# A change to a kernel

A Trainium2 kernel in raw Bass. Each change is traced through the code before it is run; then its result is given, and at the end why.

## The inputs

The reference program's inputs, by name, type and shape:

~~~text
x: float32 [8, 1, 224, 224]
L0_tok_W: float32 [256, 49]
L0_tok_b: float32 [256]
L0_tok_pos: float32 [1, 1024, 256]
L0_attn_w_qkv: float32 [768, 256]
L0_attn_b_qkv: float32 [768]
L0_attn_w_proj: float32 [256, 256]
L0_attn_b_proj: float32 [256]
L0_attn_scale: float32 []
L0_attn_riem_scale: float32 []
L0_attn_grassman_scale: float32 []
L0_attn_bn_gamma: float32 [24]
L0_attn_bn_beta: float32 [24]
L0_attn_bn_mean: float32 [24]
L0_attn_bn_var: float32 [24]
L0_attn_conv_w: float32 [8, 24]
L0_attn_conv_b: float32 [8]
L0_ffn_gamma: float32 [256]
L0_ffn_beta: float32 [256]
L0_ffn_Wr: float32 [256, 8]
L0_ffn_br: float32 [8]
L0_ffn_W1: float32 [8, 256, 512]
L0_ffn_b1: float32 [8, 512]
L0_ffn_W2: float32 [8, 512, 256]
L0_ffn_b2: float32 [8, 256]
~~~

## The kernel

This version passes the check below. Parts that the changes do not touch are left out, as marked.

~~~python
from contextlib import ExitStack
import concourse.bass as bass
from concourse import mybir
F32 = mybir.dt.float32
F16 = mybir.dt.float16
ALU = mybir.AluOpType
ACT = mybir.ActivationFunctionType
AX_X = mybir.AxisListType.X
ds = bass.ds
P = 128
B = 8
N = 1024
C = 256
H = 8
HD = C // H
NT = N // P
TILES = B * NT
CK = C // P
PD = 49
E = 8
F = 512
# ... lines 22 to 29 stand in the diff
    def __init__(self, sem, per=1, credit=0):
        self.sem, self.per, self.credit = sem, per, credit
    def start(self, eng):
        eng.sem_inc(self.sem, self.per * self.credit)
    def done(self, t):
        return (t + (1 + self.credit)) * self.per
    def freed(self, t, depth):
        assert depth <= self.credit
        return (t + (1 + self.credit - depth)) * self.per
class Maker:
    def __init__(self, nc, ctx, prefix):
        self.nc, self.ctx, self.prefix = nc, ctx, prefix
    def sb(self, name, shape, dt=F32):
        return self.ctx.enter_context(self.nc.sbuf_tensor(f"{self.prefix}_{name}", shape, dt))
    def ps(self, name, shape, dt=F32):
        return self.ctx.enter_context(self.nc.psum_tensor(f"{self.prefix}_{name}", shape, dt))
    def count(self, name, per=1, credit=0):
        return Count(self.ctx.enter_context(self.nc.semaphore(f"{self.prefix}_{name}")), per, credit)
def embed_and_project(nc, a, dr, hs):
    with ExitStack() as ctx:
# ... lines 50 to 81 left out
        weights = m.count("weights", 16 * 6)
# ... lines 83 to 111 left out
        block = ctx.enter_context(nc.Block())
# ... lines 113 to 119 left out
        def load_patches(eng, b, half):
            c = slice(half * N // 2, (half + 1) * N // 2)
            eng.dma_start(pat[:, c], a["pat"][b if isinstance(b, int) else ds(b, 1), :, c]).then_inc(pat_in[half].sem, 16)
        @block.sync
        def _(sp):
            load_patches(sp, 0, 0)
            load_patches(sp, 0, 1)
            sp.dma_start(tok_w[:], a["tok_w"]).then_inc(weights.sem, 16)
            sp.dma_start(pos_b[:], a["pos"]).then_inc(weights.sem, 16)
            sp.dma_start(tok_b[:], a["tok_b"]).then_inc(weights.sem, 16)
            sp.dma_start(w_qkv[:], a["w_qkv"]).then_inc(weights.sem, 16)
            sp.dma_start(b_qkv[:], a["b_qkv"]).then_inc(weights.sem, 16)
# ... lines 132 to 162 left out
        def _(pool):
            nc.gpsimd.memset(mhalf[:], -0.5).then_inc(half_ready.sem, 1)
            nc.gpsimd.memset(eps[:], EPS).then_inc(half_ready.sem, 1)
            pool.wait_ge(half_ready.sem, 2)
            with pool.Fori(0, TILES // 4) as quad:
                for t in range(4):
                    T = quad * 4 + t
                    pool.wait_ge(mv_done.sem, mv_done.done(T))
                    nc.gpsimd.tensor_tensor(veps[:, t:t + 1], mv[:, t, 1:2], eps[:], ALU.add).then_inc(ve_done.sem, 1)
                    pool.wait_ge(ve_done.sem, ve_done.done(T))
                    nc.gpsimd.tensor_tensor(rstd[:, t:t + 1], veps[:, t:t + 1], mhalf[:], ALU.pow).then_inc(rstd_done.sem, 1)
        @block.scalar
        def _(act):
# ... lines 176 to 189 left out
            def body(b, first, last):
                for t in range(NT):
                    if t in (0, 4) and not last:
                        act.wait_ge(tok_mm.sem, tok_mm.done(b * NT + t + 3))
                        load_patches(act, b + 1, t // 4)
                    if t < NT - 1 or not last:
                        z_t(*at(b, t + 1))
                    if t or not first:
                        qk_t(*at(b, t - 1))
                    if t == 0:
                        act.wait_ge(qk_done.sem, qk_done.done(b * NT))
                        act.wait_ge(top_store.sem, top_store.freed(b, 1))
                        nc.scalar.copy(top[:], qk[0:HD, 0, :]).then_inc(top_done.sem, 1)
# ... lines 203 to 206 left out
        def _(dve):
# ... lines 208 to 255 left out
            def body(b, first, last):
                for t in range(NT):
                    tail(*at(b, t))
                    if t < NT - 1 or not last:
                        z_low(*at(b, t + 1))
                    if t < NT - 2 or not last:
                        normed(*at(b, t + 2))
                    if t < NT - 3 or not last:
                        head(*at(b, t + 3))
                    if t or not first:
                        low_part(*at(b, t - 1))
# ... lines 267 to 275 left out
        def _(pe):
# ... lines 277 to 315 left out
            def body(b, first, last):
                for t in range(NT):
                    qkv(*at(b, t))
                    if t < NT - 1 or not last:
                        z_t(*at(b, t + 1))
                    if t or not first:
                        grams(*at(b, t - 1))
                    if t < NT - 4 or not last:
                        tokens(*at(b, t + 4))
# ... lines 325 to 330 left out
def orthonormal_operands(nc, a, dr):
    with ExitStack() as ctx:
# ... lines 333 to 349 left out
        rden = m.sb("rden", [P, HD])
# ... lines 351 to 357 left out
        ps = [m.ps(f"ps{k}", [P, 512]) for k in range(4)]
# ... lines 359 to 369 left out
        rden_done = m.count("rden_done")
        w_done = m.count("w_done")
        ot_done = m.count("ot_done")
# ... lines 373 to 379 left out
        rh_done = m.count("rh_done")
        rl_done = m.count("rl_done")
        mm = m.count("mm", credit=16)
# ... lines 383 to 385 left out
        block = ctx.enter_context(nc.Block())
        @block.sync
        def _(sp):
# ... lines 389 to 429 left out
        def _(pool):
# ... lines 431 to 455 left out
        def _(dve):
            lo_o.start(dve)
            dve.wait_ge(loaded.sem, loaded.done(0))
            for step in range(HD + LAG):
# ... lines 460 to 470 left out
                if n > 0:
                    dve.wait_ge(piv_done.sem, j + 1)
                    nc.vector.reciprocal(rpiv[:, j:j + 1], piv[:, j:j + 1]).then_inc(rpiv_done.sem, 1)
# ... lines 474 to 478 left out
                if n > 0:
                    dve.wait_ge(rpiv_done.sem, j + 1)
                    nc.vector.tensor_scalar(lcol[:, j, j + 1:HD], g[:, j, j + 1:HD], rpiv[:, j:j + 1], None,
                                            ALU.mult).then_inc(col_done.sem, 1)
                if i >= 0 and k > 0:
                    dve.wait_ge(rbeta_done.sem, i + 1)
                    nc.vector.scalar_tensor_tensor(den[:, i:i + 1], rbeta[:, i:i + 1], piv[:, i:i + 1], top[:, i, i:i + 1],
                                                   ALU.mult, ALU.subtract).then_inc(den_done.sem, 1)
                    nc.vector.scalar_tensor_tensor(w[:, 0:k], g[:, i, i + 1:HD], rbeta[:, i:i + 1], top[:, i, i + 1:HD],
                                                   ALU.mult, ALU.subtract).then_inc(w_done.sem, 1)
                if n > 0:
                    dve.wait_ge(col_done.sem, j + 1)
                    og = outer_g[:, 0:n * n].rearrange("p (i k) -> p i k", i=n)
                    nc.vector.tensor_tensor(og, lcol[:, j, j + 1:HD].unsqueeze(2).broadcast_to([P, n, n]),
                                            g[:, j:j + 1, j + 1:HD].broadcast_to([P, n, n]), ALU.mult).then_inc(og_done.sem, 1)
                if i >= 0 and k > 0:
                    dve.wait_ge(den_done.sem, i + 1)
                    nc.vector.reciprocal(rden[:, i:i + 1], den[:, i:i + 1]).then_inc(rden_done.sem, 1)
# ... lines 497 to 500 left out
                if i >= 0 and k > 0:
                    ot = outer_t[:, 0:k * k].rearrange("p (i k) -> p i k", i=k)
                    dve.wait_ge(rden_done.sem, i + 1)
                    dve.wait_ge(w_done.sem, i + 1)
                    nc.vector.scalar_tensor_tensor(ot, top[:, i + 1:HD, i:i + 1].broadcast_to([P, k, k]), rden[:, i:i + 1],
                                                   w[:, 0:k].unsqueeze(1).broadcast_to([P, k, k]), ALU.mult, ALU.mult
                                                   ).then_inc(ot_done.sem, 1)
                    dve.wait_ge(ot_done.sem, i + 1)
# ... lines 509 to 512 left out
            nc.vector.tensor_tensor(lt[:].rearrange("p k i -> p i k"), li[:], rbeta[:].unsqueeze(2).broadcast_to([P, HD, HD]),
                                    ALU.mult).then_inc(out_done.sem, 1)
            with dve.Fori(0, B // 2) as b2:
                for s in range(2):
                    b = b2 * 2 + s
                    dve.wait_ge(rt_in[s].sem, rt_in[s].done(b2))
                    dve.wait_ge(mm.sem, mm.done(8 * b - 1))
                    nc.vector.tensor_scalar(rt_hi[:], rt[:, s], GR, None, ALU.mult).then_inc(rh_done.sem, 1)
                    dve.wait_ge(rh_done.sem, rh_done.done(b))
                    nc.vector.scalar_tensor_tensor(rt_lo[:], rt[:, s], GR, rt_hi[:], ALU.mult, ALU.subtract
                                                   ).then_inc(rl_done.sem, 1)
# ... lines 524 to 531 left out
        def _(act):
            with act.Fori(0, B // 2) as b2:
                for s in range(2):
                    b = b2 * 2 + s
                    act.wait_ge(stores[s].sem, stores[s].freed(b2, 1))
                    for x in range(4):
                        for h in range(2):
                            act.wait_ge(mm.sem, mm.done(b * 8 + (2 * x + h)))
                            nc.scalar.copy(hi[:, s, x, h * 512:(h + 1) * 512], ps[(2 * x + h) % 4][:]).then_inc(hi_o.sem, 1)
        @block.tensor
        def _(pe):
            mm.start(pe)
            with pe.Fori(0, B // 2) as b2:
                for s in range(2):
                    b = b2 * 2 + s
                    pe.wait_ge(qt_in[s].sem, qt_in[s].done(b2))
                    pe.wait_ge(rl_done.sem, rl_done.done(b))
                    for x in range(4):
                        for h in range(2):
                            pe.wait_ge(lo_o.sem, lo_o.freed(b * 8 + (2 * x + h), 4))
                            c = slice(h * 512, (h + 1) * 512)
                            g = x % 2 * 2 + x // 2
                            for n, (r, part) in enumerate(((rt_hi, 0), (rt_hi, 1), (rt_lo, 0))):
                                last = pe.matmul(ps[(2 * x + h) % 4][:], r[:, g, :], qt[:, s, part, x, c], start=(n == 0), stop=(n == 2))
                            last.then_inc(mm.sem, 1)
def attention(nc, a, dr, hs):
    with ExitStack() as ctx:
        m = Maker(nc, ctx, "p3")
        NB = B * NT
        ident = m.sb("ident", [P, P])
        w_proj = m.sb("w_proj", [P, CK, C])
        b_proj = m.sb("b_proj", [P, 1, C])
        mix_w = m.sb("mix_w", [P, 3, H])
# ... lines 565 to 634 stand in the diff
            body(0, True, False)
            with eng.Fori(1, NB - 1) as blk:
                body(blk, False, False)
            body(NB - 1, False, True)
# ... lines 639 to 749 stand in the diff
                ins.then_inc(fold, 1)
                dve.wait_ge(fold, steps[0])
            dve.wait_ge(consts.sem, consts.done(0))
# ... lines 753 to 759 stand in the diff
            for n, w in ((2, 0), (3, 1)):
                link(nc.vector.tensor_tensor(cw[:, w], mix_w[:], coef[:, n].unsqueeze(2).broadcast_to([P, 3, H]), ALU.mult))
# ... lines 762 to 778 stand in the diff
            def shift(s, g):
                c = slice(g % 2, g % 2 + 1)
                dve.wait_ge(mx_done.sem, mx_done.done(2 * s + 1))
                nc.vector.tensor_scalar(mxc[:, c], mx[:, g % 2, 0:1], mx[:, g % 2, 1:2], const_x[:], ALU.max, ALU.add
# ... lines 783 to 927 stand in the diff
        NB = B * N // 512
        TB = 512 // P
        HT = F // P
        ident = m.sb("ident", [P, P])
        norm = m.sb("norm", [P, 2, CK])
        w_r = m.sb("w_r", [P, CK, E])
        b_r = m.sb("b_r", [P, E])
        b1 = m.sb("b1", [P, E, HT])
        b2 = m.sb("b2", [E, C])
        iota = m.sb("iota", [P, E])
        half = m.sb("half", [P, TB])
        eps = m.sb("eps", [P, TB])
# ... lines 940 to 973 left out
        consts = m.count("consts", 16 * 7)
# ... lines 975 to 980 left out
        pool_set = m.count("pool_set")
# ... lines 982 to 1005 left out
        gh_done = m.count("gh_done", credit=4)
        gl_done = m.count("gl_done", credit=4)
# ... lines 1008 to 1011 left out
        block = ctx.enter_context(nc.Block())
        def blocks(eng, body):
            with eng.Fori(0, NB - 1) as blk:
                body(blk, False)
            body(NB - 1, True)
# ... lines 1017 to 1024 left out
        def _(sp):
# ... lines 1026 to 1032 left out
            def body(blk, last):
                if not last:
                    sp.wait_ge(acc_done.sem, acc_done.done(blk * YU + (TB - 1)))
                    sp.dma_start(hc[:], hs[:, ds(blk * TB + TB, TB), :]).then_inc(hc_in.sem, 16)
                sp.wait_ge(acc_done.sem, acc_done.done(blk * YU + (YU - 1)))
                sp.dma_start(out[ds(blk * TB, TB)].rearrange("t p c -> p t c"), o[:]).then_inc(stored.sem, 16)
# ... lines 1039 to 1041 left out
        def _(pool):
# ... lines 1043 to 1080 left out
        def _(act):
            gt_done.start(act)
            gh_done.start(act)
            def scaled(blk, c):
# ... lines 1085 to 1087 left out
                nc.scalar.activation(xf[:, c, :], ps_x[:], ACT.Identity, bias=norm[:, 1, c:c + 1],
                                     scale=norm[:, 0, c:c + 1]).then_inc(xf_done.sem, 1)
# ... lines 1090 to 1095 left out
            def high_part(blk):
                act.wait_ge(xf_done.sem, xf_done.done(2 * blk + 1))
                act.wait_ge(h_mm.sem, h_mm.freed(blk * (4 * E), 1))
                nc.scalar.copy(x_hi[:], xf[:]).then_inc(x_hi_done.sem, 1)
# ... lines 1100 to 1119 left out
            def body(blk, last):
                hidden(blk, 0)
                for e in range(E):
                    if e < E - 1:
                        hidden(blk, e + 1)
                    if not last and e in steps:
                        steps[e](blk + 1)
            blocks(act, body)
        @block.vector
        def _(dve):
# ... lines 1130 to 1158 left out
            def normalised(blk):
                hold(xt_mm, xt_mm.freed(2 * blk + 1, 2))
                centred(2 * blk + 1, z, xh, xh_done)
# ... lines 1162 to 1196 left out
            def low(blk, e):
# ... lines 1198 to 1226 left out
            def body(blk, last):
# ... lines 1228 to 1243 left out
        def _(pe):
# ... lines 1245 to 1269 left out
            def hidden(blk, e):
                if not isinstance(blk, int) or blk == 0:
                    wait_parts(pe, e)
                for t in range(HT):
                    u = blk * (4 * E) + (4 * e + t)
                    pe.wait_ge(gh_done.sem, gh_done.freed(u, 4))
# ... lines 1276 to 1282 left out
            def outputs(blk, e):
                for t in range(TB):
                    u = blk * YU + (4 * (e + 1) + t)
                    pe.wait_ge(acc_done.sem, acc_done.freed(u, 2))
# ... lines 1287 to 1290 left out
                    if t == 0:
                        pe.wait_ge(gl_done.sem, gl_done.done(blk * (4 * E) + (4 * e + 3)))
# ... lines 1293 to 1299 left out
            pe.wait_ge(consts.sem, consts.done(0))
            for k in sorted(steps):
                steps[k](0)
            def body(blk, last):
                pe.wait_ge(x_lo_done.sem, x_lo_done.done(blk))
                hidden(blk, 0)
                pe.wait_ge(gt_done.sem, gt_done.done(blk))
                outputs(blk, -1)
                for e in range(E):
                    if e < E - 1:
                        hidden(blk, e + 1)
                    outputs(blk, e)
                    if not last and e in steps:
                        steps[e](blk + 1)
            blocks(pe, body)
def program(nc, a, out):
    with ExitStack() as ctx:
# ... lines 1317 to 1325 left out
        dr = {
# ... lines 1327 to 1340 left out
def kernel(**inputs):
# ... lines 1342 to 1348 left out
    laid = {
        "pat": x,
        "tok_w": i["tok_W"].T,
        "pos": i["tok_pos"].reshape(NT, P, C).transpose(1, 0, 2),
        "tok_b": rows(i["tok_b"]),
        "w_qkv": i["attn_w_qkv"].T.reshape(CK, P, 3 * C).transpose(1, 0, 2),
        "b_qkv": rows(i["attn_b_qkv"]),
        "ident": np.eye(P, dtype=np.float32),
    }
    heads = [g * 4 + pr * 2 + hp for pr in range(2) for g in range(2) for hp in range(2)]
    kinds = lambda v: np.repeat(v.reshape(3, H)[:, heads].T, GS, axis=0)
    laid |= {
        "w_proj": i["attn_w_proj"].T.reshape(CK, P, C).transpose(1, 0, 2),
        "b_proj": rows(i["attn_b_proj"]).reshape(P, 1, C),
        "mix_w": np.repeat(i["attn_conv_w"].reshape(H, 3, H)[:, :, heads].transpose(2, 1, 0), GS, axis=0),
        "bn": np.stack([kinds(i["attn_bn_" + k]) for k in ("gamma", "beta", "mean", "var")]
# ... lines 1365 to 1370 stand in the diff
        "w_r": i["ffn_Wr"].reshape(CK, P, E).transpose(1, 0, 2),
        "b_r": rows(i["ffn_br"]),
        "b1": i["ffn_b1"].reshape(E, F // P, P).transpose(2, 0, 1),
        "b2": i["ffn_b2"],
        "iota": rows(np.arange(E, dtype=np.float32)),
        "w1": i["ffn_W1"].reshape(E, CK, P, F).transpose(2, 0, 1, 3).reshape(P, E, CK * F),
        "w2": i["ffn_W2"].reshape(E, F // P, P, C).transpose(2, 0, 1, 3).reshape(P, E, F // P * C),
    }
    nc = bacc.Bacc("TRN2", target_bir_lowering=False, num_devices=1)
    arrays, aps = {}, {}
    for name, v in laid.items():
        arrays[f"in_{name}"] = np.ascontiguousarray(v)
# ... lines 1383 to 1387 left out
~~~

## The check

Each version is built for the chip and then run in the instruction-level simulator with its race detector on. The run must end, and the outputs must be finite and agree with the reference within bounds. A version can fail by a data race, a semaphore race, a deadlock, NaN or inf, wrong values, a read of memory that it has not written, or a refusal by the build. The simulator fills memory that was never written with NaN and refuses most reads of bytes that still belong to an earlier tile.

## Change 1, to the kernel above

~~~diff
--- before.py
+++ after.py
@@ -22,8 +22,9 @@
 EPS = 1e-5
 WX = 64.0
 GR = 32.0
-MX = 16.0
+MX = 128.0
 DX = 1 / 8
+GX = 1 / 128
 GS = 16
 NG = P // GS
 class Count:
@@ -565,70 +566,74 @@
         bn = m.sb("bn", [P, 5, 3])
         mask = m.sb("mask", [P, GS])
         conv_b = m.sb("conv_b", [P, 1])
+        pick = m.sb("pick", [P, CK, P])
         half = m.sb("half", [P, 3])
         eps = m.sb("eps", [P, 3])
         ones = m.sb("ones", [P, 1])
-        one = m.sb("one", [P, 1], F16)
         coef = m.sb("coef", [P, 4, 3])
         cw = m.sb("cw", [P, 2, 3, H])
         mixer = m.sb("mixer", [P, 3, H, GS])
         shifter = m.sb("shifter", [P, 3, H, GS])
         const = m.sb("const", [P, 1])
+        const_x = m.sb("const_x", [P, 1])
+        mix_h = m.sb("mix_h", [P, 3, P], F16)
+        mix_l = m.sb("mix_l", [P, 3, P], F16)
         keys = m.sb("keys", [P, 2, 4, N], F16)
         v = m.sb("v", [P, NT, C])
-        q_in = m.sb("q_in", [P, 16, P], F16)
-        q_bd = m.sb("q_bd", [P, 16, NG, 2 * GS], F16)
-        mix_h = m.sb("mix_h", [P, 2, P], F16)
-        mix_l = m.sb("mix_l", [P, 2, P], F16)
-        const_x = m.sb("const_x", [P, 1])
-        s_h = m.sb("s_h", [P, 4, 2, 512], F16)
-        s_l = m.sb("s_l", [P, 4, 2, 512], F16)
-        s_dd = m.sb("s_dd", [P, 2, 512])
-        s_gg = m.sb("s_gg", [P, 4, 512])
+        q_bd = m.sb("q_bd", [P, 16, 2, P], F16)
+        s_h = m.sb("s_h", [P, 2, 3, 2, 512], F16)
+        s_l = m.sb("s_l", [P, 2, 3, 2, 512], F16)
+        dd = m.sb("dd", [P, 2, 512])
+        gg = m.sb("gg", [P, 2, 512])
         mx = m.sb("mx", [P, 2, 2])
         mxc = m.sb("mxc", [P, 2])
         bias = m.sb("bias", [P, 2])
         p = m.sb("p", [P, 2, N])
         pt = m.sb("pt", [P, NT, H, P])
-        sums = m.sb("sums", [P, 2, 2])
-        total = m.sb("total", [P, 2])
-        rden = m.sb("rden", [P, 2])
+        sums = m.sb("sums", [P, NG])
+        rden = m.sb("rden", [P, NG])
+        spread = m.sb("spread", [P, NG, GS])
+        rd = m.sb("rd", [P, CK, P])
         ot = m.sb("ot", [P, CK, P])
         delta = m.sb("delta", [P, 1, C])
         ps_d = m.ps("ps_d", [P, 2, 512])
-        ps_g = m.ps("ps_g", [P, 512])
+        ps_g = m.ps("ps_g", [P, 2, 512])
         ps_a = m.ps("ps_a", [P, 2, 512])
         ps_t = m.ps("ps_t", [P, NT, P])
-        ps_m = m.ps("ps_m", [P, 1, 512])
-        consts = m.count("consts", 16 * 7)
+        consts = m.count("consts", 16 * 8)
         set_up = m.count("set_up")
         pool_set = m.count("pool_set")
         fold = m.ctx.enter_context(nc.semaphore("p3_fold"))
         powed = m.count("powed")
-        k_in = {(kind, mh): m.count(f"k_in_{kind}{mh}", 64) for kind in range(2) for mh in range(2)}
+        shift_mm = m.count("shift_mm")
+        k_in = [m.count(f"k_in{kind}", 16 * 4) for kind in range(2)]
         v_in = m.count("v_in", 16)
-        qn_in = m.count("qn_in", 64)
-        qb_done = m.count("qb_done", credit=2)
-        d_mm = m.count("d_mm", credit=2 * NG)
-        g_mm = m.count("g_mm", credit=2 * NG)
-        mix_mm = m.count("mix_mm", credit=4)
-        tr_mm = m.count("tr_mm", credit=2)
-        pv_mm = m.count("pv_mm", credit=2)
+        q_in = [m.count(f"q_in{hf}", 16 * 4) for hf in range(2)]
+        d_mm = m.count("d_mm")
+        g_mm = m.count("g_mm")
+        mix_mm = m.count("mix_mm")
+        tr_mm = m.count("tr_mm")
+        pv_mm = m.count("pv_mm")
+        rd_mm = m.count("rd_mm")
         pj_mm = m.count("pj_mm")
-        dh_done = m.count("dh_done", 3)
-        dl_done = m.count("dl_done", credit=2)
-        gg_done = m.count("gg_done", credit=1)
-        dd_done = m.count("dd_done", credit=2)
+        dh_done = m.count("dh_done")
+        dd_done = m.count("dd_done")
+        gg_done = m.count("gg_done")
+        gh_done = m.count("gh_done")
+        dl_done = m.count("dl_done")
+        rh_done = m.count("rh_done")
+        rl_done = m.count("rl_done")
+        gl_done = m.count("gl_done")
         mx_done = m.count("mx_done")
         mxc_done = m.count("mxc_done")
         bias_done = m.count("bias_done")
-        p_done = m.count("p_done", credit=2)
-        total_done = m.count("total_done")
-        pt_done = m.count("pt_done", credit=1)
+        p_done = m.count("p_done")
+        pt_done = m.count("pt_done")
         rden_done = m.count("rden_done")
-        pn_done = m.count("pn_done")
-        otc_done = m.count("otc_done")
-        delta_done = m.count("delta_done", credit=1)
+        spread_done = m.count("spread_done")
+        rd_done = m.count("rd_done")
+        ot_done = m.count("ot_done")
+        delta_done = m.count("delta_done")
         h_done = m.count("h_done")
         block = ctx.enter_context(nc.Block())
         def blocks(eng, body):
@@ -639,111 +644,110 @@
         @block.sync
         def _(sp):
             for tile, name in ((ident, "ident"), (w_proj, "w_proj"), (b_proj, "b_proj"), (mix_w, "mix_w"), (bn, "bn"),
-                               (mask, "mask"), (conv_b, "conv_b")):
+                               (mask, "mask"), (conv_b, "conv_b"), (pick, "pick")):
                 sp.dma_start(tile[:], a[name]).then_inc(consts.sem, 16)
-            def queries(b, nb, blk):
-                col = sp.snap(nb * P) if not isinstance(nb, int) else nb * P
-                if blk is not None:
-                    sp.wait_ge(qb_done.sem, qb_done.done(2 * blk - 1))
+            def queries(b, nb, hf):
+                col = sp.snap(nb * P + hf * 64) if not isinstance(nb, int) else nb * P + hf * 64
                 for hp in range(2):
                     for dup in range(2):
                         r = hp * 64 + dup * HD
-                        sp.dma_start(q_in[r:r + HD], dr["queries"][ds(b, 1), hp * HD:(hp + 1) * HD, :, ds(col, P)]
-                                     ).then_inc(qn_in.sem, 16)
-            with sp.Fori(0, B) as b:
-                sp.wait_ge(qb_done.sem, qb_done.done(2 * NT * b - 1))
-                queries(b, 0, None)
-                for mh in range(2):
-                    for kind, sem in ((0, d_mm), (1, g_mm)):
-                        sp.wait_ge(sem.sem, sem.done(b * (2 * NG * NT) - 2 + mh))
-                        for hp in range(2):
-                            for part in range(2):
-                                r = hp * 64 + part * HD
-                                sp.dma_start(keys[r:r + HD, kind, :, mh * 512:(mh + 1) * 512],
-                                             dr["keys"][ds(b, 1), hp * HD:(hp + 1) * HD, kind, part, :, mh * 512:(mh + 1) * 512]
-                                             ).then_inc(k_in[kind, mh].sem, 16)
+                        sp.dma_start(q_bd[r:r + HD, :, hp, hf * 64:hf * 64 + 64],
+                                     dr["queries"][ds(b, 1), hp * HD:(hp + 1) * HD, :, ds(col, 64)]
+                                     ).then_inc(q_in[hf].sem, 16)
+            def keys_of(b):
+                for kind in range(2):
+                    for hp in range(2):
+                        for part in range(2):
+                            r = hp * 64 + part * HD
+                            sp.dma_start(keys[r:r + HD, kind], dr["keys"][ds(b, 1), hp * HD:(hp + 1) * HD, kind, part]
+                                         ).then_inc(k_in[kind].sem, 16)
+            sp.wait_ge(pool_set.sem, 5)
+            queries(0, 0, 0)
+            keys_of(0)
+            queries(0, 0, 1)
+            sp.dma_start(v[:], dr["v"][ds(0, 1)]).then_inc(v_in.sem, 16)
+            def refill(b, nb, blk):
+                sp.wait_ge(g_mm.sem, g_mm.done(blk * NG - 5))
+                queries(b, nb, 0)
+                sp.wait_ge(g_mm.sem, g_mm.done(blk * NG - 1))
+                queries(b, nb, 1)
+            with sp.Fori(1, NT) as nb:
+                refill(0, nb, nb)
+            with sp.Fori(1, B) as b:
+                sp.wait_ge(g_mm.sem, g_mm.done(b * (NG * NT) - 5))
+                queries(b, 0, 0)
+                sp.wait_ge(g_mm.sem, g_mm.done(b * (NG * NT) - 1))
+                keys_of(b)
+                queries(b, 0, 1)
                 sp.wait_ge(pv_mm.sem, pv_mm.done(b * NT - 1))
                 sp.dma_start(v[:], dr["v"][ds(b, 1)]).then_inc(v_in.sem, 16)
                 with sp.Fori(1, NT) as nb:
-                    queries(b, nb, b * NT + nb)
+                    refill(b, nb, b * NT + nb)
         @block.gpsimd
         def _(pool):
-            qb_done.start(pool)
             nc.gpsimd.memset(q_bd[:], 0.0).then_inc(pool_set.sem, 1)
             nc.gpsimd.memset(half[:], -0.5).then_inc(pool_set.sem, 1)
             nc.gpsimd.memset(eps[:], EPS).then_inc(pool_set.sem, 1)
             nc.gpsimd.memset(ones[:], 1.0).then_inc(pool_set.sem, 1)
-            nc.gpsimd.memset(one[:], 1.0).then_inc(pool_set.sem, 1)
+            nc.gpsimd.memset(sums[:], 0.0).then_inc(pool_set.sem, 1)
             pool.wait_ge(pool_set.sem, 5)
             pool.wait_ge(consts.sem, consts.done(0))
             nc.gpsimd.tensor_tensor(coef[:, 0], bn[:, 3], eps[:], ALU.add).then_inc(powed.sem, 1)
             pool.wait_ge(powed.sem, 1)
             nc.gpsimd.tensor_tensor(coef[:, 1], coef[:, 0], half[:], ALU.pow).then_inc(powed.sem, 1)
-            pool.wait_ge(powed.sem, 2)
-            with pool.Fori(0, NB) as blk:
-                for hf in range(2):
-                    pool.wait_ge(qn_in.sem, qn_in.done(blk))
-                    pool.wait_ge(g_mm.sem, g_mm.freed(blk * (2 * NG) + (8 * hf + 7), 2 * NG))
-                    for hp in range(2):
-                        r = slice(hp * 64, hp * 64 + 64)
-                        src = q_in[r, :, hf * 64:hf * 64 + 64].rearrange("p x (g n) -> p x g n", g=4)
-                        last = nc.gpsimd.tensor_tensor(q_bd[r, :, 4 * hf:4 * hf + 4, hp * GS:(hp + 1) * GS], src, one[r].unsqueeze(2).unsqueeze(3).broadcast_to([64, 16, 4, GS]), ALU.mult)
-                    last.then_inc(qb_done.sem, 1)
-        @block.scalar
-        def _(act):
-            gg_done.start(act)
-            p_done.start(act)
-            def high_part(u, k):
-                act.wait_ge(d_mm.sem, d_mm.done(u))
-                act.wait_ge(mix_mm.sem, mix_mm.freed(u, 4))
-                nc.scalar.copy(s_h[:, k, 0, :], ps_d[:, k % 2, :]).then_inc(dh_done.sem, 1)
-            def squares(u, k):
-                act.wait_ge(dd_done.sem, dd_done.freed(u, 2))
-                nc.scalar.activation(s_dd[:, k % 2, :], ps_d[:, k % 2, :], ACT.Square, scale=DX).then_inc(dh_done.sem, 1)
-                nc.scalar.activation(s_h[:, k, 1, :], ps_d[:, k % 2, :], ACT.Square, scale=DX).then_inc(dh_done.sem, 1)
-            def grass(u, k):
-                act.wait_ge(g_mm.sem, g_mm.done(u))
-                act.wait_ge(mix_mm.sem, mix_mm.freed(u, 4))
-                nc.scalar.activation(s_gg[:, k, :], ps_g[:], ACT.Square).then_inc(gg_done.sem, 1)
-            def weights(s, g, mh):
-                if mh == 0:
-                    act.wait_ge(bias_done.sem, bias_done.done(s))
-                    act.wait_ge(tr_mm.sem, tr_mm.freed(s, 2))
-                nc.scalar.activation(p[:, g % 2, mh * 512:(mh + 1) * 512], ps_a[:, mh, :], ACT.Exp,
-                                     scale=1 / MX, bias=bias[:, g % 2:g % 2 + 1], accum_out=sums[:, g % 2, mh:mh + 1]
-                                     ).then_inc(p_done.sem, 1)
+            def low_parts(s, k, second):
+                pool.wait_ge(rh_done.sem, rh_done.done(s))
+                if second:
+                    pool.wait_ge(mix_mm.sem, mix_mm.done(2 * s - 3))
+                nc.gpsimd.tensor_tensor(s_l[:, k, 1], dd[:], s_h[:, k, 1], ALU.subtract).then_inc(rl_done.sem, 1)
+                pool.wait_ge(gh_done.sem, gh_done.done(s))
+                nc.gpsimd.tensor_tensor(s_l[:, k, 2], gg[:], s_h[:, k, 2], ALU.subtract).then_inc(gl_done.sem, 1)
             def body(blk, first, last):
                 for g in range(NG):
                     s = blk * NG + g
-                    more = not (last and g == NG - 1)
-                    k = 2 * ((g + 1) % 2)
-                    if more:
-                        high_part(2 * s + 2, k)
-                        squares(2 * s + 2, k)
-                        grass(2 * s + 2, k)
-                        high_part(2 * s + 3, k + 1)
-                    weights(s, g, 0)
-                    weights(s, g, 1)
-                    if more:
-                        squares(2 * s + 3, k + 1)
-                        grass(2 * s + 3, k + 1)
-                    if g == 2 and not first:
-                        outputs_t(blk - 1)
-            def outputs_t(blk):
-                act.wait_ge(pv_mm.sem, pv_mm.done(blk))
-                nc.scalar.copy(ot[:].rearrange("p c n -> p (c n)"), ps_m[:, 0, 0:CK * P]).then_inc(otc_done.sem, 1)
-            for u in range(2):
-                high_part(u, u)
-                squares(u, u)
-                grass(u, u)
+                    if not (last and g == NG - 1):
+                        low_parts(s + 1, (g + 1) % 2, g or not first)
+            low_parts(0, 0, False)
+            blocks(pool, body)
+        @block.scalar
+        def _(act):
+            def features(s, k, start, second):
+                act.wait_ge(d_mm.sem, d_mm.done(s))
+                if second:
+                    act.wait_ge(mix_mm.sem, mix_mm.done(2 * s - 3))
+                nc.scalar.copy(s_h[:, k, 0], ps_d[:]).then_inc(dh_done.sem, 1)
+                if not start:
+                    act.wait_ge(rl_done.sem, rl_done.done(s - 1))
+                nc.scalar.activation(dd[:], ps_d[:], ACT.Square, scale=DX).then_inc(dd_done.sem, 1)
+                act.wait_ge(g_mm.sem, g_mm.done(s))
+                nc.scalar.activation(s_h[:, k, 2], ps_g[:], ACT.Square, scale=GX).then_inc(gh_done.sem, 1)
+                if not start:
+                    act.wait_ge(gl_done.sem, gl_done.done(s - 1))
+                nc.scalar.activation(gg[:], ps_g[:], ACT.Square, scale=GX).then_inc(gg_done.sem, 1)
+            def weights(s, g, second, spread_of):
+                act.wait_ge(bias_done.sem, bias_done.done(s))
+                if second:
+                    act.wait_ge(tr_mm.sem, tr_mm.done(s - 2))
+                if spread_of is not None:
+                    act.wait_ge(rden_done.sem, rden_done.done(spread_of))
+                nc.scalar.activation(p[:, g % 2].rearrange("p (h n) -> p h n", h=2), ps_a[:], ACT.Exp, scale=1 / MX,
+                                     bias=bias[:, g % 2:g % 2 + 1], accum_out=sums[:, g:g + 1]).then_inc(p_done.sem, 1)
+            def denominators(blk):
+                act.wait_ge(rd_mm.sem, rd_mm.done(blk))
+                nc.scalar.copy(rd[:], ps_t[:, 4:6]).then_inc(rd_done.sem, 1)
+            def body(blk, first, last):
+                for g in range(NG):
+                    s = blk * NG + g
+                    if not (last and g == NG - 1):
+                        features(s + 1, (g + 1) % 2, False, g or not first)
+                    if g == 1 and not first:
+                        denominators(blk - 1)
+                    weights(s, g, g > 1 or not first, blk - 1 if g == 0 and not first else None)
+            features(0, 0, True, False)
             blocks(act, body)
-            outputs_t(NB - 1)
+            denominators(NB - 1)
         @block.vector
         def _(dve):
-            pt_done.start(dve)
-            delta_done.start(dve)
-            dl_done.start(dve)
-            dd_done.start(dve)
             steps = [0]
             def link(ins):
                 steps[0] += 1
@@ -753,7 +757,7 @@
             dve.wait_ge(powed.sem, 2)
             link(nc.vector.tensor_tensor(coef[:, 0], bn[:, 0], coef[:, 1], ALU.mult))
             link(nc.vector.tensor_tensor(coef[:, 2], coef[:, 0], bn[:, 4], ALU.mult))
-            for kind, by in enumerate((MX, MX / DX ** 2, MX / GR ** 4)):
+            for kind, by in enumerate((MX, MX / DX ** 2, MX / (GR ** 4 * GX ** 2))):
                 link(nc.vector.tensor_scalar(coef[:, 2, kind:kind + 1], coef[:, 2, kind:kind + 1], by, None, ALU.mult))
             link(nc.vector.tensor_tensor(coef[:, 3], bn[:, 2], coef[:, 0], ALU.mult))
             link(nc.vector.tensor_tensor(coef[:, 3], bn[:, 1], coef[:, 3], ALU.subtract))
@@ -762,17 +766,18 @@
                 for kind in range(3):
                     link(nc.vector.tensor_tensor((mixer, shifter)[w][:, kind], cw[:, w, kind].unsqueeze(2).broadcast_to([P, H, GS]),
                                                  mask[:].unsqueeze(1).broadcast_to([P, H, GS]), ALU.mult))
-            link(nc.vector.tensor_copy(mix_h[:], mixer[:, 0:2].rearrange("p k o n -> p k (o n)")))
-            nc.vector.tensor_tensor(mix_l[:], mixer[:, 0:2].rearrange("p k o n -> p k (o n)"), mix_h[:], ALU.subtract
+            link(nc.vector.tensor_copy(mix_h[:], mixer[:].rearrange("p k o n -> p k (o n)")))
+            nc.vector.tensor_tensor(mix_l[:], mixer[:].rearrange("p k o n -> p k (o n)"), mix_h[:], ALU.subtract
                                     ).then_inc(set_up.sem, 1)
-            dve.wait_ge(pv_mm.sem, 2)
-            link(nc.vector.tensor_tensor(const[:], ps_m[:, 0, 0:1], conv_b[:], ALU.add))
+            dve.wait_ge(shift_mm.sem, 1)
+            link(nc.vector.tensor_tensor(const[:], ps_t[:, 0, 0:1], conv_b[:], ALU.add))
             link(nc.vector.tensor_scalar(const_x[:], const[:], MX, None, ALU.mult))
-            def low_dots(u, k):
-                dve.wait_ge(dh_done.sem, dh_done.done(u))
-                nc.vector.tensor_tensor(s_l[:, k, 0, :], ps_d[:, k % 2, :], s_h[:, k, 0, :], ALU.subtract).then_inc(dl_done.sem, 1)
-            def low_squares(k):
-                nc.vector.tensor_tensor(s_l[:, k, 1, :], s_dd[:, k % 2, :], s_h[:, k, 1, :], ALU.subtract).then_inc(dd_done.sem, 1)
+            def low_dots(s, k):
+                dve.wait_ge(dh_done.sem, dh_done.done(s))
+                nc.vector.tensor_tensor(s_l[:, k, 0], ps_d[:], s_h[:, k, 0], ALU.subtract).then_inc(dl_done.sem, 1)
+            def high_squares(s, k):
+                dve.wait_ge(dd_done.sem, dd_done.done(s))
+                nc.vector.tensor_copy(s_h[:, k, 1], dd[:]).then_inc(rh_done.sem, 1)
             def maximum(s, g, mh):
                 dve.wait_ge(mix_mm.sem, mix_mm.done(2 * s + mh))
                 nc.vector.tensor_reduce(mx[:, g % 2, mh:mh + 1], ps_a[:, mh, :], AX_X, ALU.max).then_inc(mx_done.sem, 1)
@@ -783,145 +788,144 @@
                                         ).then_inc(mxc_done.sem, 1)
                 dve.wait_ge(mxc_done.sem, mxc_done.done(s))
                 nc.vector.tensor_scalar(bias[:, c], mxc[:, c], -1 / MX, const[:], ALU.mult, ALU.add).then_inc(bias_done.sem, 1)
-            def normalised(s, g):
-                c = slice(g % 2, g % 2 + 1)
-                dve.wait_ge(p_done.sem, p_done.done(2 * s + 1))
-                nc.vector.tensor_tensor(total[:, c], sums[:, g % 2, 0:1], sums[:, g % 2, 1:2], ALU.add).then_inc(total_done.sem, 1)
-                dve.wait_ge(total_done.sem, total_done.done(s))
-                nc.vector.reciprocal(rden[:, c], total[:, c]).then_inc(rden_done.sem, 1)
-                dve.wait_ge(rden_done.sem, rden_done.done(s))
-                nc.vector.tensor_scalar(p[:, g % 2, :], p[:, g % 2, :], rden[:, c], None, ALU.mult).then_inc(pn_done.sem, 1)
-            def weights_t(s, g, blk, first):
+            def denominators(blk, s):
+                dve.wait_ge(p_done.sem, p_done.done(s - 1))
+                nc.vector.reciprocal(rden[:], sums[:]).then_inc(rden_done.sem, 1)
+                dve.wait_ge(rden_done.sem, rden_done.done(blk))
+                nc.vector.tensor_tensor(spread[:], rden[:].unsqueeze(2).broadcast_to([P, NG, GS]),
+                                        mask[:].unsqueeze(1).broadcast_to([P, NG, GS]), ALU.mult).then_inc(spread_done.sem, 1)
+            def weights_t(s, g, blk):
                 dve.wait_ge(tr_mm.sem, tr_mm.done(s))
-                if g == 0 and not first:
+                if blk is not None:
                     dve.wait_ge(pv_mm.sem, pv_mm.done(blk - 1))
                 nc.vector.tensor_copy(pt[:, :, :, g * GS:(g + 1) * GS], ps_t[:].rearrange("p t (o n) -> p t o n", o=H)
                                       ).then_inc(pt_done.sem, 1)
+            def outputs(blk):
+                dve.wait_ge(rd_done.sem, rd_done.done(blk))
+                nc.vector.tensor_tensor(ot[:], ps_t[:, 0:2], rd[:], ALU.mult).then_inc(ot_done.sem, 1)
             def residual(blk):
                 dve.wait_ge(pj_mm.sem, pj_mm.done(blk))
-                nc.vector.tensor_tensor(delta[:], ps_m[:, :, 0:C], b_proj[:], ALU.add).then_inc(delta_done.sem, 1)
+                nc.vector.tensor_tensor(delta[:].rearrange("p a (c n) -> p (a c) n", c=CK), ps_t[:, 4:6],
+                                        b_proj[:].rearrange("p a (c n) -> p (a c) n", c=CK), ALU.add).then_inc(delta_done.sem, 1)
                 dve.wait_ge(delta_done.sem, delta_done.done(blk))
                 nc.vector.tensor_tensor(hs[:, ds(blk, 1), :], hs[:, ds(blk, 1), :], delta[:], ALU.add).then_inc(h_done.sem, 1)
             def body(blk, first, last):
                 for g in range(NG):
                     s = blk * NG + g
-                    more = not (last and g == NG - 1)
-                    k = 2 * ((g + 1) % 2)
+                    if not (last and g == NG - 1):
+                        low_dots(s + 1, (g + 1) % 2)
+                        high_squares(s + 1, (g + 1) % 2)
+                    if g == 1 and not first:
+                        outputs(blk - 1)
+                    if g == 2 and not first:
+                        residual(blk - 1)
                     maximum(s, g, 0)
-                    if g or not first:
-                        normalised(s - 1, (g - 1) % NG)
-                    if more:
-                        low_dots(2 * s + 2, k)
+                    if g == 0 and not first:
+                        denominators(blk - 1, s)
                     maximum(s, g, 1)
                     shift(s, g)
-                    if more:
-                        low_squares(k)
                     if g or not first:
-                        weights_t(s - 1, (g - 1) % NG, blk, first)
-                    if more:
-                        low_dots(2 * s + 3, k + 1)
-                        low_squares(k + 1)
-                    if g == 4 and not first:
-                        residual(blk - 1)
-            for u in range(2):
-                low_dots(u, u)
-                low_squares(u)
+                        weights_t(s - 1, (g - 1) % NG, blk if g == 1 and not first else None)
+            low_dots(0, 0)
+            high_squares(0, 0)
             blocks(dve, body)
-            normalised(NB * NG - 1, NG - 1)
-            weights_t(NB * NG - 1, NG - 1, NB - 1, False)
+            denominators(NB - 1, NB * NG)
+            weights_t(NB * NG - 1, NG - 1, None)
+            outputs(NB - 1)
             residual(NB - 1)
             dve.wait_ge(h_done.sem, h_done.done(NB - 1))
         @block.tensor
         def _(pe):
-            d_mm.start(pe)
-            g_mm.start(pe)
-            mix_mm.start(pe)
-            tr_mm.start(pe)
-            pe.sem_inc(pv_mm.sem, 1)
             pe.wait_ge(pool_set.sem, 5)
             pe.wait_ge(set_up.sem, 1)
             for kind in range(3):
-                last_mm = pe.matmul(ps_m[:, 0, 0:1], shifter[:, kind].rearrange("p o n -> p (o n)"), ones[:], start=(kind == 0),
+                last_mm = pe.matmul(ps_t[:, 0, 0:1], shifter[:, kind].rearrange("p o n -> p (o n)"), ones[:], start=(kind == 0),
                                     stop=(kind == 2))
-            last_mm.then_inc(pv_mm.sem, 1)
-            def scores(blk, g, mh, kind):
-                u = 2 * (blk * NG + g) + mh
+            last_mm.then_inc(shift_mm.sem, 1)
+            def scores(blk, g, start):
+                s = blk * NG + g
                 if g % 4 == 0:
-                    pe.wait_ge(qb_done.sem, qb_done.done(2 * blk + g // 4))
-                if g == 0:
-                    pe.wait_ge(k_in[kind, mh].sem, k_in[kind, mh].done(blk // NT))
-                if kind:
-                    pe.wait_ge(gg_done.sem, gg_done.freed(u, 1))
-                else:
-                    pe.wait_ge(dl_done.sem, dl_done.freed(u, 2))
-                ps = ps_g[:] if kind else ps_d[:, mh, :]
-                for part in range(2):
-                    for pair in range(4):
-                        last_mm = pe.matmul(ps[pair * 32:(pair + 1) * 32], q_bd[:, kind * 8 + part * 4 + pair, g, :],
-                                            keys[:, kind, pair, mh * 512:(mh + 1) * 512], start=(part == 0),
-                                            stop=(part == 1))
-                last_mm.then_inc((g_mm if kind else d_mm).sem, 1)
-            def mixed(s, g, mh):
-                u = 2 * s + mh
-                k = 2 * (g % 2) + mh
-                pe.wait_ge(p_done.sem, p_done.freed(u, 2))
-                for kind, low in enumerate((dl_done, dd_done)):
-                    pe.wait_ge(low.sem, low.done(u))
-                    pe.matmul(ps_a[:, mh, :], mix_h[:, kind], s_h[:, k, kind, :], start=(kind == 0), stop=False)
-                    pe.matmul(ps_a[:, mh, :], mix_h[:, kind], s_l[:, k, kind, :], start=False, stop=False)
-                    pe.matmul(ps_a[:, mh, :], mix_l[:, kind], s_h[:, k, kind, :], start=False, stop=False)
-                pe.wait_ge(gg_done.sem, gg_done.done(u))
-                pe.matmul(ps_a[:, mh, :], mixer[:, 2].rearrange("p o n -> p (o n)"), s_gg[:, k, :], start=False, stop=True
-                          ).then_inc(mix_mm.sem, 1)
-            def transposed(s, g):
-                pe.wait_ge(pn_done.sem, pn_done.done(s))
-                pe.wait_ge(pt_done.sem, pt_done.freed(s, 1))
+                    pe.wait_ge(q_in[g // 4].sem, q_in[g // 4].done(blk))
+                for kind, (ps, mm) in enumerate(((ps_d, d_mm), (ps_g, g_mm))):
+                    if g == 0:
+                        pe.wait_ge(k_in[kind].sem, k_in[kind].done(blk // NT))
+                    if not start:
+                        if kind:
+                            pe.wait_ge(gg_done.sem, gg_done.done(s - 1))
+                        else:
+                            pe.wait_ge(dd_done.sem, dd_done.done(s - 1))
+                            pe.wait_ge(dl_done.sem, dl_done.done(s - 1))
+                    for mh in range(2):
+                        for part in range(2):
+                            for pair in range(4):
+                                last_mm = pe.matmul(ps[pair * 32:(pair + 1) * 32, mh],
+                                                    q_bd[:, kind * 8 + part * 4 + pair, :, g * GS:(g + 1) * GS],
+                                                    keys[:, kind, pair, mh * 512:(mh + 1) * 512], start=(part == 0),
+                                                    stop=(part == 1))
+                    last_mm.then_inc(mm.sem, 1)
+            def mixed(s, k, mh, start):
+                if mh == 0 and not start:
+                    pe.wait_ge(p_done.sem, p_done.done(s - 1))
+                for kind, low in enumerate((dl_done, rl_done, gl_done)):
+                    if mh == 0:
+                        pe.wait_ge(low.sem, low.done(s))
+                    pe.matmul(ps_a[:, mh], mix_h[:, kind], s_h[:, k, kind, mh], start=(kind == 0), stop=False)
+                    pe.matmul(ps_a[:, mh], mix_l[:, kind], s_h[:, k, kind, mh], start=False, stop=False)
+                    last_mm = pe.matmul(ps_a[:, mh], mix_h[:, kind], s_l[:, k, kind, mh], start=False, stop=(kind == 2))
+                last_mm.then_inc(mix_mm.sem, 1)
+            def transposed(s, g, second, blk):
+                pe.wait_ge(p_done.sem, p_done.done(s))
+                if second:
+                    pe.wait_ge(pt_done.sem, pt_done.done(s - 1))
+                if blk is not None and g == 0:
+                    pe.wait_ge(ot_done.sem, ot_done.done(blk - 1))
+                if blk is not None and g == 1:
+                    pe.wait_ge(delta_done.sem, delta_done.done(blk - 1))
                 for t in range(NT):
                     last_mm = pe.transpose(ps_t[:, t, :], p[:, g % 2, t * P:(t + 1) * P], ident[:])
                 last_mm.then_inc(tr_mm.sem, 1)
             def weighted(blk):
                 pe.wait_ge(pt_done.sem, pt_done.done(blk * NG + NG - 1))
                 pe.wait_ge(v_in.sem, v_in.done(blk // NT))
-                pe.wait_ge(delta_done.sem, delta_done.freed(blk, 1))
                 for t in range(NT):
                     for c in range(CK):
                         for o in range(4 * c, 4 * c + 4):
                             r = o % 4 * HD
-                            last_mm = pe.matmul(ps_m[r:r + HD, 0, c * P:(c + 1) * P], v[:, t, o * HD:(o + 1) * HD], pt[:, t, o, :],
+                            last_mm = pe.matmul(ps_t[r:r + HD, c], v[:, t, o * HD:(o + 1) * HD], pt[:, t, o, :],
                                                 start=(t == 0 and c == 0), stop=(t == NT - 1), skip_group_check=True)
                 last_mm.then_inc(pv_mm.sem, 1)
-            def projected(blk):
-                pe.wait_ge(otc_done.sem, otc_done.done(blk))
+                pe.wait_ge(spread_done.sem, spread_done.done(blk))
                 for c in range(CK):
-                    last_mm = pe.matmul(ps_m[:, 0, 0:C], ot[:, c, :], w_proj[:, c, :], start=(c == 0), stop=(c == CK - 1))
+                    last_mm = pe.matmul(ps_t[:, 4 + c], pick[:, c], spread[:].rearrange("p g n -> p (g n)"), start=(c == 0),
+                                        stop=True, skip_group_check=True)
+                last_mm.then_inc(rd_mm.sem, 1)
+            def projected(blk, s):
+                pe.wait_ge(ot_done.sem, ot_done.done(blk))
+                if s is not None:
+                    pe.wait_ge(pt_done.sem, pt_done.done(s))
+                for c in range(CK):
+                    last_mm = pe.matmul(ps_t[:, 4:6], ot[:, c, :], w_proj[:, c, :], start=(c == 0), stop=(c == CK - 1))
                 last_mm.then_inc(pj_mm.sem, 1)
             def body(blk, first, last):
                 for g in range(NG):
                     s = blk * NG + g
-                    ahead = (blk, g + 1) if g < NG - 1 else (blk + 1, 0)
-                    more = not (last and g == NG - 1)
-                    mixed(s, g, 0)
+                    start = first and g == 0
+                    mixed(s, g % 2, 0, start)
+                    mixed(s, g % 2, 1, start)
+                    if not start:
+                        transposed(s - 1, (g - 1) % NG, g > 1 or not first, None if first else blk)
+                    if not (last and g >= NG - 2):
+                        scores(*((blk, g + 2) if g < NG - 2 else (blk + 1, g + 2 - NG)), False)
+                    if g == 0 and not first:
+                        weighted(blk - 1)
                     if g == 1 and not first:
-                        weighted(blk - 1)
-                    if more:
-                        scores(*ahead, 0, 0)
-                    mixed(s, g, 1)
-                    if more:
-                        scores(*ahead, 0, 1)
-                        scores(*ahead, 1, 0)
-                    if g or not first:
-                        transposed(s - 1, (g - 1) % NG)
-                    if more:
-                        scores(*ahead, 1, 1)
-                    if g == 3 and not first:
-                        projected(blk - 1)
-            for mh in range(2):
-                for kind in range(2):
-                    scores(0, 0, mh, kind)
+                        projected(blk - 1, s - 1)
+            scores(0, 0, True)
+            scores(0, 1, False)
             blocks(pe, body)
-            transposed(NB * NG - 1, NG - 1)
+            transposed(NB * NG - 1, NG - 1, True, None)
             weighted(NB - 1)
-            projected(NB - 1)
+            projected(NB - 1, None)
 def experts(nc, a, hs, out):
     with ExitStack() as ctx:
         m = Maker(nc, ctx, "p4")
@@ -1365,6 +1369,7 @@
                        + [rows(np.stack([i["attn_scale"], i["attn_riem_scale"], i["attn_grassman_scale"]]))], axis=1),
         "mask": np.tile(np.eye(GS, dtype=np.float32), (H, 1)),
         "conv_b": np.repeat(i["attn_conv_b"], GS).reshape(P, 1),
+        "pick": np.repeat(np.eye(H, dtype=np.float32).repeat(GS, axis=0), HD, axis=1).reshape(P, CK, P),
     }
     laid |= {
         "norm": np.stack([i["ffn_gamma"].reshape(CK, P).T, i["ffn_beta"].reshape(CK, P).T], axis=1),
~~~

### Trace

1. Hunks in order.
- Constants: MX becomes 128 and GX = 1/128 is new.
- Tiles: `pick`, two-deep `s_h`/`s_l` with three kinds, single `dd` and `gg`, `sums`/`rden` per group, `spread`, `rd`. `q_bd` is now filled by DMA. `ps_m` goes and `ps_g` becomes two banks.
- Counters: nearly all lose their credit. `dh_done` goes from three increments per unit to one. `gh_done`, `rl_done`, `gl_done`, `rh_done`, `rd_mm` and others are new.
- SP: `q_bd` halves, keys and v are loaded against `g_mm` and `pv_mm`.
- Pool: memsets, then `low_parts`. ACT: `features`, `weights`, `denominators`.
- DVE: set-up, `low_dots`, `high_squares`, `denominators`, `outputs`, `residual`.
- PE: `scores`, `mixed`, `transposed`, `weighted`, `projected`.
- Host: `pick` is laid out.

2. PSUM space. `ps_d`, `ps_g` and `ps_a` take two banks each. `ps_t` is 8*128*4 = 4096 B, two banks. The total is eight of eight, which fits. `ps_t` slots 0..3 lie in one bank and 4..7 in the next.

3. SBUF space. `pt` is 32 KiB, `keys` 16, `v` 8, `q_bd` 8, `s_h` and `s_l` 12 each, `dd`+`gg` 8, `p` 8. `hs`, if it is 64 tiles of 256 floats, is 64. With the small tiles this is near 180 KiB, clear of about 208.

4. Scaling. `ps_g` squared with GX carries GX², and the coefficient divides by `GR ** 4 * GX ** 2`. MX enters `coef` and `const_x` and leaves through 1/MX in `weights` and `bias`. These agree.

5. SP reloads. `refill` at blk=1 waits `g_mm.done(3)` (value 4), so groups 0..3 of block 0 have been scored. The d matmuls precede g in each `scores`, and PE matmuls complete in program order, so both kinds have read columns 0..63. `done(7)` covers the second half. At a new batch, `keys_of(b)` follows `done(b*64-1)`. v follows `pv_mm.done(b*8-1)`. `q_in` is per half with one load in flight, since the next load waits for scores that waited for the last. The zero memset is ordered by `pool_set` 5. Nothing fails here.

6. Do the three users of `ps_t` overlap? In block blk:
- PE at g=0 transposes group 7, then `weighted(blk-1)` waits `pt_done` for it and writes slots 0,1 and 4,5.
- At g=1, `transposed` waits `ot_done(blk-1)`. DVE signals that after `rd_done`, which ACT signals after reading slots 4:6.
- `projected` waits `pt_done(s-1)`.
- At g=2, `transposed` (argument g=1) waits `delta_done(blk-1)`.

`pt` itself is protected by `pv_mm.done(blk-1)` at DVE g=1. Each reuse has its wait.

7. Is there a cycle around g=1? DVE `outputs` needs ACT `denominators`. That follows `features(s+1)`, whose scores PE issued at g=0, and `mix_mm.done(2*s-1)` from the earlier mixed. `rd_mm` needs `spread_done`, which DVE issued at g=0 after `p_done(s-1)`. PE then needs `ot_done`, and DVE reaches `outputs` before the maximum. No cycle appears.

8. Double buffering of `s_h` and `s_l`. Group s reuses the buffer of s-2, whose last mix index is 2(s-2)+1 = 2s-3. ACT and Pool both wait on that. At s=1 there is no earlier user. DVE inherits the order through `dh_done` and `dd_done`. This holds.

9. Who orders the reads of `dd`? ACT writes `dd` with `dd_done`. DVE waits `dd_done.done(s)`, copies, and increments `rh_done`. Pool waits `rh_done.done(s)` and reads `dd`. ACT rewrites `dd` after `rl_done.done(s-1)`. Both directions are covered.

10. Who orders the reads of `gg`? The ACT order is `activation(s_h[:, k, 2], ...).then_inc(gh_done.sem, 1)`, then from s=1 a wait on `gl_done.done(s-1)`, then `activation(gg[:], ...).then_inc(gg_done.sem, 1)`. Pool does `pool.wait_ge(gh_done.sem, gh_done.done(s))`, then `tensor_tensor(s_l[:, k, 2], gg[:], s_h[:, k, 2], ALU.subtract)`.

For s=0, `gh_done` = 1 arrives when the f16 square is finished, with the write of `gg` only starting. Pool's remaining waits are `rh_done` = 1, which follows `dd_done`, an earlier ACT instruction, and for later s `mix_mm`, which belongs to s-2. Only PE waits on `gg_done`, in `scores` for s+1, and nothing carries that to Pool's read of group s.

So Pool may read `gg` before or during its write. At s=0 that can be unwritten bytes. At s=5 it can be group 4's squares. The ACT write and the Pool read are on different engines with no edge. This is a data race at the first group.

11. `ps_d` after `dh_done` lost its factor of three. DVE `low_dots` starts on `dh_done.done(s)`, raised after the first ACT copy only, and reads `ps_d[:]`. ACT then reads `ps_d[:]` again for `dd`. For s=0 no wait separates the two. The Trainium skill's page "PSUM — Partial Sum Buffer" says that two engines in one bank and quadrant collide even when both only read. Previously `dh_done` reached its value after all of ACT's reads of that unit. This is a second unordered pair, in both `ps_d` banks.

12. Remaining places. `ps_g` is read only by ACT, and PE's next write waits `gg_done(s-1)`. `ps_d` rewrites wait on both readers. `ps_a` rewrites wait `p_done(s-1)`, and `bias_done` puts both maxima before the exponent. `sums` is rewritten after `rden_done`. In `weighted`, the `start` at c=0 clears the bits over a bank's written quadrant. The c=1 columns then find clear bits and overwrite, and the `pick` matmuls do likewise in the other bank. The output view `ps_t[:, 4:6]` against a flat 256-column `w_proj` matches in element count, and the Trainium skill does not say that a build objects.

13. Weighing. The `gg` read is unordered from s=0 on every schedule, and the `ps_d` double read occurs at the same group. Both belong to the same class. A refused read of `gg` before it is written is a possible consequence, but the missing order comes before it. The forecast is that the race detector reports the Pool read of `gg` against ACT's write, or the `ps_d` bank conflict, in the first group.

Verdict before the run: it fails with a data race (chance of passing: 4 in 100).

### Result

The version was refused by the build.

~~~text
AssertionError: matmul: the stationary operand (lhsT) lowers to [[4096, 128], [128, 2], [1, 16]], which must be a [K, M] pattern with exactly one free dimension (got 3 dims including the partition dim); slice or rearrange lhsT so its free dims merge (the compiler back end: "RHS AP can only have one free dimension")
  line 1343, in program: attention(nc, a, dr, hs)
  line 837, in attention: @block.tensor
  line 923, in _: scores(0, 0, True)
  line 861, in scores: last_mm = pe.matmul(ps[pair * 32:(pair + 1) * 32, mh],
~~~

## Trying a fix

The message rejects the stationary operand in `scores(0, 0, True)`. `q_bd` is [P, 16, 2, P], so a partition row has 4096 elements. The slice `q_bd[:, ..., :, g * GS:(g + 1) * GS]` takes two `hp` blocks 128 apart, 16 columns each: `[128, 2], [1, 16]`. They merge only if the outer step is 16. The new tile shape set this off; the old one kept a group's 32 columns adjacent. A repair must restore that adjacency with DMA filling. Loading each group separately keeps three-dimensional transfers, so each half counts 16 transfers. Splitting the matmul instead would put outputs at 16-partition offsets. Steps 10 and 11 name two missing orders behind this refusal: Pool needs `gg_done`, and `low_dots` needs ACT's second `ps_d` read finished.

~~~diff
--- before.py
+++ after.py
@@ -581,5 +581,5 @@
         keys = m.sb("keys", [P, 2, 4, N], F16)
         v = m.sb("v", [P, NT, C])
-        q_bd = m.sb("q_bd", [P, 16, 2, P], F16)
+        q_bd = m.sb("q_bd", [P, 16, NG, 2 * GS], F16)
         s_h = m.sb("s_h", [P, 2, 3, 2, 512], F16)
         s_l = m.sb("s_l", [P, 2, 3, 2, 512], F16)
@@ -609,5 +609,5 @@
         k_in = [m.count(f"k_in{kind}", 16 * 4) for kind in range(2)]
         v_in = m.count("v_in", 16)
-        q_in = [m.count(f"q_in{hf}", 16 * 4) for hf in range(2)]
+        q_in = [m.count(f"q_in{hf}", 16 * 16) for hf in range(2)]
         d_mm = m.count("d_mm")
         g_mm = m.count("g_mm")
@@ -652,7 +652,8 @@
                     for dup in range(2):
                         r = hp * 64 + dup * HD
-                        sp.dma_start(q_bd[r:r + HD, :, hp, hf * 64:hf * 64 + 64],
-                                     dr["queries"][ds(b, 1), hp * HD:(hp + 1) * HD, :, ds(col, 64)]
-                                     ).then_inc(q_in[hf].sem, 16)
+                        for j in range(4):
+                            sp.dma_start(q_bd[r:r + HD, :, 4 * hf + j, hp * GS:(hp + 1) * GS],
+                                         dr["queries"][ds(b, 1), hp * HD:(hp + 1) * HD, :, ds(col + j * GS, GS)]
+                                         ).then_inc(q_in[hf].sem, 16)
             def keys_of(b):
                 for kind in range(2):
@@ -702,4 +703,5 @@
                 nc.gpsimd.tensor_tensor(s_l[:, k, 1], dd[:], s_h[:, k, 1], ALU.subtract).then_inc(rl_done.sem, 1)
                 pool.wait_ge(gh_done.sem, gh_done.done(s))
+                pool.wait_ge(gg_done.sem, gg_done.done(s))
                 nc.gpsimd.tensor_tensor(s_l[:, k, 2], gg[:], s_h[:, k, 2], ALU.subtract).then_inc(gl_done.sem, 1)
             def body(blk, first, last):
@@ -775,4 +777,5 @@
             def low_dots(s, k):
                 dve.wait_ge(dh_done.sem, dh_done.done(s))
+                dve.wait_ge(dd_done.sem, dd_done.done(s))
                 nc.vector.tensor_tensor(s_l[:, k, 0], ps_d[:], s_h[:, k, 0], ALU.subtract).then_inc(dl_done.sem, 1)
             def high_squares(s, k):
@@ -860,5 +863,5 @@
                             for pair in range(4):
                                 last_mm = pe.matmul(ps[pair * 32:(pair + 1) * 32, mh],
-                                                    q_bd[:, kind * 8 + part * 4 + pair, :, g * GS:(g + 1) * GS],
+                                                    q_bd[:, kind * 8 + part * 4 + pair, g, :],
                                                     keys[:, kind, pair, mh * 512:(mh + 1) * 512], start=(part == 0),
                                                     stop=(part == 1))
~~~

Each stationary slice becomes 32 adjacent columns, in the same order and with the same zero blocks, and `q_bd` keeps its size. Each half now counts 256 per block, 16384 after 64 blocks. The added waits name earlier ACT work of the same group, so they close no cycle. Remaining risks are the expression `col + j * GS`, the larger semaphore count, and later build checks such as the `ps_t[:, 4:6]` output of `projected`, which the refusal kept from running. Chance of passing: 66 in 100.

The patched version passed the check.

The run confirms that the build accepts the new operand and that the program passes with both added orders; neither wait was tested alone, and it was not run on a chip. The patch cures the fault for the check. "A repair must restore that adjacency" is too strong: one constant step would also give one free dimension. Given up: four DMAs per half become 16, and `low_dots` no longer overlaps ACT's second read of `ps_d`.

## Why change 1 failed

The rule, exactly one free dimension for lhsT, comes from the message. The passing kernel kept it because Pool rearranged `q_in` into `[P, 16, NG, 2 * GS]`, so that the index `g` left one contiguous run of 32. The change dropped that copy and let the DMA write whole 64-column runs, which set a group's two `hp` halves apart.

On a chip. The build refuses this version, so no program exists and nothing reaches a chip.

The trace in hindsight. No step visited the stationary operand of `scores`. Step 5 followed the loads into `q_bd` and their semaphores, and step 12 asked about the shape of `ps_t[:, 4:6]`, which the patched version keeps and the build accepts. Neither expanded the slice `:, g * GS:(g + 1) * GS`, although the diff showed a contiguous operand removed for it.

The pairs in steps 10 and 11 follow from the printed waits, but no run reports either: the build stopped the failing version, and the patched version already orders both. The forecast of step 13 and the kind of failure in the verdict are false: the build refused the version, so the race detector never ran. Step 13 also puts the two pairs in one class, but the `gg` pair is a write against a read, while the `ps_d` pair is two reads of one bank, a bank collision on the chip.

To carry over. When a change re-lays a matmul's stationary operand, write its sliced pattern as step and count pairs and check that the free dims merge into one, before tracing semaphores.
